# A change to a kernel

A Trainium2 kernel in raw Bass. Each change is traced through the code before it is run; then its result is given, and at the end why.

## The inputs

From the reference program:

~~~python
kernel_name = 'mk_macaron_d1_jaxref_r4_7f045b'
~~~

The reference program's inputs, by name, type and shape:

~~~text
L0_attn_hidden: float32 [8, 1024, 256]
L0_attn_Wk: float32 [64, 256]
L0_attn_Wv: float32 [64, 256]
L0_attn_Wq: float32 [64, 256]
L0_attn_Wo: float32 [256, 64]
L0_attn_ckw: float32 [64, 4]
L0_attn_ckb: float32 [64]
L0_attn_cvw: float32 [64, 4]
L0_attn_cvb: float32 [64]
L0_attn_cqw: float32 [64, 4]
L0_attn_cqb: float32 [64]
L0_attn_mW1: float32 [64, 64]
L0_attn_mW2: float32 [64, 64]
L0_attn_aW: float32 [64, 256]
L0_attn_ab: float32 [64]
L0_attn_eW: float32 [64, 256]
L0_attn_eb: float32 [64]
L0_attn_tW: float32 [64, 256]
L0_attn_tb: float32 [64]
L0_attn_norm_g: float32 [256]
L0_attn_gW: float32 [256, 256]
L0_attn_gb: float32 [256]
L0_ffn_gate_w: float32 [256, 8]
L0_ffn_w1: float32 [8, 256, 1024]
L0_ffn_w2: float32 [8, 1024, 256]
~~~

## The kernel

This version passes the check below. Parts that the changes do not touch are left out, as marked.

~~~python
from contextlib import ExitStack
import concourse.bass as bass
from concourse import mybir
F32 = mybir.dt.float32
F32R = mybir.dt.float32r
BF16 = mybir.dt.bfloat16
I32 = mybir.dt.int32
ALU = mybir.AluOpType
ACT = mybir.ActivationFunctionType
AX = mybir.AxisListType
P = 128
B, S, H = 8, 1024, 256
D = 64
# ... lines 14 to 17 left out
KH = H // P
E, F, CAP = 8, 1024, 320
SLOTS = E * CAP
ST = SLOTS // P
PAIRS = E // 2
PT = ST // PAIRS
TURNS = (PT + 1) // 2
KF = F // P
# ... lines 26 to 38 left out
class Router:
    def __init__(self, nc, sems, ctx, ps, t, name, tiles, blocks):
        def sb(n, shape, dt=F32):
            return ctx.enter_context(nc.sbuf_tensor(f"{name}_{n}", shape, dt))
# ... lines 43 to 55 left out
        self.table = ps[:, 2, 0:3 * ST]
        self.counts = [(ps[:, 1, 0:E * n], ps[:, 3, 0:E * n])] if blocks == 1 else [
            (ps[:, b, 0:E * n], ps[:, b, E * n:2 * E * n]) for b in (3, 0)]
# ... lines 59 to 70 left out
    def slots(self, dve, q, lg):
# ... lines 72 to 86 left out
        v.tensor_scalar(slot[:], rank[:], -float(CAP), float(E * CAP) - 1.0, ALU.mult, ALU.add).then_inc(chain, 1)
# ... lines 88 to 105 left out
        v.tensor_scalar(over[:], pos[:], float(CAP), BIG, ALU.is_gt, ALU.mult).then_inc(chain, 1)
# ... lines 107 to 116 left out
    def hots(self, dve, q):
        v, t, n = self.nc.vector, self.t, self.tiles
        hot, rows, pairs, shape = self.col_hot, self.row_hot, n // 2, [P, n // 2, ST, 2]
# ... lines 120 to 131 left out
        for i in range(pairs // 8):
            g, part = slice(8 * i, 8 * i + 8), [P, 8, P, 2]
            v.tensor_tensor(rows[:, g, :, :], bc(row[:, g, :, :], part), bc(two.unsqueeze(1), part),
# ... lines 135 to 164 left out
def route(nc, sems, ctx, ps, t, name, weights):
    router = Router(nc, sems, ctx, ps, t, name, NT, 1)
    with nc.Block() as block:
        @block.sync
        def _(sp):
            for u in Weights.UNITS:
                weights.load(sp, 0, u)
        @block.scalar
        def _(act):
            weights.first_high(act)
        @block.gpsimd
        def _(pool):
            pool.wait_ge(router.index_ready, 1)
            weights.gather(0)
        @block.vector
        def _(dve):
# ... lines 181 to 183 left out
            weights.first_low(dve)
        @block.tensor
        def _(pe):
            router.count(pe, 0)
            router.tabulate(pe, 0)
class Weights:
    UNITS = ("up", 0), ("up", 1), ("down", 0), ("down", 1)
    def __init__(self, nc, ctx, sems, t, name, rows_dram, passes_before):
        def sb(n, unit, dt):
            shape = [P, KH, F] if unit[0] == "up" else [P, KF, H]
            return ctx.enter_context(nc.sbuf_tensor(f"{name}_{n}_{unit[0]}{unit[1]}", shape, dt))
        self.nc, self.t, self.rows_dram, self.passes_before = nc, t, rows_dram, passes_before
        self.rows = t["rows"]
        self.gathered = [sems[f"pool_dma_gathered_{i}"] for i in range(PT)]
        self.raw = t["raw"]
        self.high = {u: sb("high", u, F32R) for u in self.UNITS}
        self.low = {u: sb("low", u, F32R) for u in self.UNITS}
        self.loaded = {u: sems[f"loaded_{u[0]}{u[1]}"] for u in self.UNITS}
        self.high_done = {u: sems[f"high_done_{u[0]}{u[1]}"] for u in self.UNITS}
        self.low_done = {u: sems[f"low_done_{u[0]}{u[1]}"] for u in self.UNITS}
    def load(self, sp, g, u):
        dram = self.t["w1" if u[0] == "up" else "w2"]
        sp.dma_start(self.raw[u][:], dram[bass.ds(g * 2 + u[1], 1), :, :].rearrange("o (k p) n -> p (o k) n", p=P)
                     ).then_inc(self.loaded[u], 16)
    def gather(self, g):
        for i in range(PT):
            j = g * PT + i
            self.nc.gpsimd.indirect_dma_start(self.rows[:, j, :], None, self.rows_dram,
                                              bass.IndirectOffsetOnAxis(self.t["gather_index"][:, j:j + 1], 0),
                                              bounds_check=TOK - 1, oob_is_err=False).then_inc(self.gathered[i], 16)
    def first_high(self, act):
        for u in self.UNITS:
            act.wait_ge(self.loaded[u], 16)
            for f in range(KF):
                self.nc.scalar.copy(self.piece(self.high, u, f), self.piece(self.raw, u, f)
                                    ).then_inc(self.high_done[u], 1)
    def low_piece(self, dve, g, u, f):
        dve.wait_ge(self.high_done[u], KF * g + f + 1)
        self.nc.vector.tensor_tensor(self.piece(self.low, u, f), self.piece(self.raw, u, f),
# ... lines 223 to 229 stand in the diff
        return w[u][:, :, f * P:(f + 1) * P] if u[0] == "up" else w[u][:, f:f + 1, :]
def experts(nc, sems, ctx, ps, t, name, weights, result_dram, x_copy=None, copied=None, later=None, spent=None):
    def sem(n):
        return sems[n]
    def sb(n, shape, dt=F32):
        return ctx.enter_context(nc.sbuf_tensor(f"{name}_{n}", shape, dt))
    UP, DOWN = Weights.UNITS[0:2], Weights.UNITS[2:4]
    rows, gathered, before = weights.rows, weights.gathered, weights.passes_before * PAIRS
    stats = sb("stats", [P, PT, 6])
    moments = sb("moments", [P, PT, 2])
    rstd = sb("rstd", [P, PT])
    var_eps = sb("var_eps", [P, PT])
    spare = sb("spare", [P, 1])
    normed = sb("normed", [P, PT, H])
    normedT = sb("normedT", [P, KH, PT * P])
    normedT_high, normedT_low = sb("normedT_high", [P, KH, PT * P], F32R), sb("normedT_low", [P, KH, PT * P], F32R)
    lg = sb("lg", [P, PT, E])
    lmax = sb("lmax", [P, PT])
# ... lines 248 to 255 stand in the diff
    moments_done = sem("moments_done")
    rstd_done = sem("rstd_done")
    var_done = sem("var_done")
    normed_ready = sem("normed_ready")
    turned = sem("turned")
    turned_copied = sem("turned_copied")
    turned_split = sem("turned_split")
    logits_done = sem("logits_done")
    lg_copied = sem("lg_copied")
    lmax_done = sem("lmax_done")
    lg_shifted = sem("lg_shifted")
    exp_done = sem("exp_done")
    den_done = sem("den_done")
    inv_done = sem("inv_done")
    prob_ready = sem("prob_ready")
# ... lines 271 to 281 stand in the diff
        def _(sp):
            for s in spent.values() if spent else ():
                sp.sem_clear(s)
            for i in range(PT):
                sp.wait_ge(gathered[i], 16 * (before + 1))
# ... lines 287 to 292 stand in the diff
                sp.dma_start(*x_copy).then_inc(copied, 16)
            units(1, DOWN)
            with sp.Fori(2, PAIRS) as g:
                units(g, Weights.UNITS)
            if later:
                for u in UP:
                    sp.wait_ge(weights.low_done[u], PAIRS * KF)
                for dst, src in later.loads:
                    sp.dma_start(dst, src).then_inc(later.loaded, 16)
                sp.wait_ge(scattered, 16 * ST)
                later.load_first(sp)
        @block.gpsimd
        def _(pool):
            def power_of(nth, n):
                pool.wait_ge(var_done, nth + 1)
                nc.gpsimd.tensor_tensor(rstd[:, n], var_eps[:, n], t["minus_half"][:, n], ALU.pow).then_inc(rstd_done, 1)
# ... lines 309 to 325 stand in the diff
            weights.gather(1)
            gathered_rows(1)
            weights.gather(2)
            power(1)
            gathered_rows(2)
            weights.gather(3)
            if copied is not None:
                pool.wait_ge(copied, 32)
            for g in range(PAIRS):
                if 0 < g < PAIRS - 1:
                    power(g + 1)
                scatter(g)
                if later and g == PAIRS - 2:
                    later.round_low(pool)
            pool.wait_ge(scattered, 16 * (weights.passes_before + 1) * ST)
        @block.vector
        def _(dve):
            v = nc.vector
            def norm_tiles(g, tiles):
                for i in tiles:
                    dve.wait_ge(gathered[i], 16 * (before + g + 1))
                    v.bn_stats(stats[:, i, :], rows[:, bass.ds(g * PT + i, 1), :].rearrange("p o h -> p (o h)")
                               ).then_inc(stats_done, 1)
                dve.wait_ge(stats_done, PT * g + tiles.stop)
# ... lines 350 to 352 left out
                dve.wait_ge(moments_done, PT * g + tiles.stop)
                n = slice(tiles.start, tiles.stop)
                v.tensor_scalar(var_eps[:, n], moments[:, n, 1], LN_EPS, None, ALU.add).then_inc(var_done, 1)
            def norm(g):
                norm_tiles(g, range(PT))
            def normalise_tiles(g, tiles, nth):
                dve.wait_ge(rstd_done, nth + 1)
                for i in tiles:
                    v.tensor_scalar(normed[:, i, :], rows[:, bass.ds(g * PT + i, 1), :].rearrange("p o h -> p (o h)"),
                                    moments[:, i, 0:1], rstd[:, i:i + 1], ALU.subtract,
                                    ALU.mult).then_inc(normed_ready, 1)
            def normalise(g):
                dve.wait_ge(turned, TURNS * g)
                normalise_tiles(g, range(PT), g + 1)
            def split_turned(g, i):
                dve.wait_ge(turned_copied, TURNS * g + i + 1)
                n = slice(TILES[i].start * P, TILES[i].stop * P)
                v.tensor_tensor(normedT_low[:, :, n], normedT[:, :, n], normedT_high[:, :, n].bitcast(F32),
                                ALU.subtract).then_inc(turned_split, 1)
            def shifted_logits(g):
                dve.wait_ge(logits_done, g + 1)
                v.tensor_copy(lg[:], ps[:, 5, 0:PT * E].rearrange("p (i e) -> p i e", e=E)).then_inc(lg_copied, 1)
                dve.wait_ge(lg_copied, g + 1)
                v.tensor_reduce(lmax[:], lg[:], AX.X, ALU.max).then_inc(lmax_done, 1)
                dve.wait_ge(lmax_done, g + 1)
                v.tensor_tensor(lg[:], lg[:], bc(lmax[:].unsqueeze(2), [P, PT, E]),
                                ALU.subtract).then_inc(lg_shifted, 1)
            def probability(g, first):
                dve.wait_ge(exp_done, g + 1)
# ... lines 382 to 388 stand in the diff
                dve.wait_ge(prob_ready, g + 1)
            def low_piece(g, u, f):
# ... lines 391 to 407 stand in the diff
                    low_piece(g + 1, UP[0], f)
            def pair(g, first, last):
                for f in range(KF):
# ... lines 411 to 451 stand in the diff
            pair(0, True, False)
            with dve.Fori(1, PAIRS - 1) as g:
                pair(g, False, False)
            pair(PAIRS - 1, False, True)
        @block.scalar
        def _(act):
            s = nc.scalar
            def high_piece(g, u, f):
                if f == 0:
                    act.wait_ge(weights.loaded[u], 16 * g + 16)
# ... lines 462 to 468 stand in the diff
                if i == 0 and not first:
                    act.wait_ge(up_done[1], KF * g)
                act.wait_ge(turned, TURNS * g + i + 1)
                n = slice(TILES[i].start * P, TILES[i].stop * P)
                src = ps[:, i % 2, 0:KH * (n.stop - n.start)].rearrange("p (k c) -> p k c", k=KH)
                s.copy(normedT[:, :, n], src)
                s.copy(normedT_high[:, :, n], src).then_inc(turned_copied, 1)
            def exponentials(g):
                act.wait_ge(lg_shifted, g + 1)
# ... lines 478 to 487 stand in the diff
                        turned_tiles(0, 2, True)
                    relu(g, 0, f, first)
                    if not first:
                        high_piece(g, DOWN[1], f)
                for f in range(KF):
                    relu(g, 1, f, first)
                    if f == 2:
                        exponentials(g)
                    if not last:
                        high_piece(g + 1, UP[0], f)
                if last and later:
                    later.round_high(act)
                if not last:
                    for f in range(KF):
                        high_piece(g + 1, UP[1], f)
                    for f in range(KF):
                        high_piece(g + 1, DOWN[0], f)
                    for i in range(TURNS):
                        turned_tiles(g + 1, i, False)
            turned_tiles(0, 0, True)
            turned_tiles(0, 1, True)
# ... lines 509 to 513 left out
        def _(pe):
            mm = nc.tensor.matmul
            def passes(dst, high_l, low_l, high_r, low_r, start, stop):
                mm(dst, high_l, high_r, start=start, stop=False)
                mm(dst, high_l, low_r, start=False, stop=False)
                return mm(dst, low_l, high_r, start=False, stop=stop)
            def logits(g, first):
# ... lines 521 to 523 left out
                for j in range(PT):
                    for k in range(KH):
                        last = mm(ps[:, 5, j * E:(j + 1) * E], normedT[:, k, j * P:(j + 1) * P], t["gate_w"][:, k, :],
                                  start=(k == 0), stop=(k == KH - 1))
                last.then_inc(logits_done, 1)
            def turn(g, i, first):
                tiles = TILES[i]
                if i == 2 or i == 0 and not first:
                    pe.wait_ge(turned_copied, TURNS * g + i // 2)
                for j in tiles:
                    pe.wait_ge(normed_ready, PT * g + j + 1)
                    for k in range(KH):
                        at = (k * len(tiles) + j - tiles.start) * P
                        last = nc.tensor.transpose(ps[:, i % 2, at:at + P], normed[:, j, k * P:(k + 1) * P],
                                                   t["ident"][:])
                last.then_inc(turned, 1)
            def up(g, i, first):
                pe.wait_ge(turned_split, TURNS * g + TURNS - 1 + i)
                for f in range(KF):
                    if first and i == 0 and f == 2:
                        turn(0, 2, True)
                    pe.wait_ge(weights.low_done[UP[i]], KF * g + f + 1)
                    if KF * i + f >= 3 or not first:
                        pe.wait_ge(relu_split, 2 * KF * g + KF * i + f - 2)
                    for k in range(KH):
                        m, n = slice(f * P, (f + 1) * P), slice(i * CAP, (i + 1) * CAP)
                        last = passes(ps[:, 2 + (KF * i + f) % 3, 0:CAP], weights.high[UP[i]][:, k, m],
# ... lines 551 to 581 stand in the diff
            with pe.Fori(1, PAIRS - 1) as g:
                pair(g, False, False)
            pair(PAIRS - 1, False, True)
def first_route(nc, sems, moe, ctx, ps, t, xT_dram, weights, x_copy, x_copied):
    def sem(n):
        return sems[n]
    def sb(n, shape, dt=F32):
        return ctx.enter_context(nc.sbuf_tensor(f"first_{n}", shape, dt))
    GROUP, BLOCK, FLIGHT, WIDE = 8, 32, 4, 32
    GROUPS, BLOCKS, PER = NT // GROUP, NT // BLOCK, BLOCK // GROUP
    router = Router(nc, moe, ctx, ps, t, "first", BLOCK, BLOCKS)
    xt = [sb(f"xt{i}", [P, KH, GROUP * P]) for i in range(FLIGHT)]
    along = [sb(f"along{i}", [P, 2, P]) for i in range(2)]
    stage, mean, gate_wide = sb("stage", [P, 4, P]), sb("mean", [P, E]), sb("gate_wide", [P, KH, WIDE])
    def logits_of(q):
        return ps[:, 4 + 2 * q:6 + 2 * q, :].rearrange("p a (n c) -> p (a n) c", c=WIDE)[:, :, 0:E]
    gate_loaded, consts = sem("gate_loaded"), sem("consts")
    loaded = [sem(f"loaded{i}") for i in range(FLIGHT)]
    mean_done, prepared = sem("mean_done"), sem("prepared")
    made, copied, placed = sem("made"), sem("copied"), sem("placed")
    loads = [(t["ident"][:], t["d_ident"]), (stage[:, 0, :], t["d_upper"]), (stage[:, 1, :], t["d_ones"]),
             (stage[:, 2, :], t["d_iota"]), (t["rank_of_expert"][:], t["d_rank"]), (t["partition"][:], t["d_partition"])]
    with nc.Block() as block:
        @block.sync
        def _(sp):
            sp.dma_start(t["gate_w"][:], t["d_gate_w"].rearrange("(k p) e -> p k e", p=P)).then_inc(gate_loaded, 16)
            sp.dma_start(stage[:, 3, :], t["d_mean_w"]).then_inc(gate_loaded, 16)
            for i in range(GROUPS):
                if i >= FLIGHT:
                    sp.wait_ge(made, i - FLIGHT + 1)
                sp.dma_start(xt[i % FLIGHT][:], xT_dram[:, i * GROUP * P:(i + 1) * GROUP * P].rearrange("(k p) n -> p k n", p=P)
                             ).then_inc(loaded[i % FLIGHT], 16)
            for u in Weights.UNITS:
                weights.load(sp, 0, u)
            sp.dma_start(x_copy[0][0], x_copy[1][0]).then_inc(x_copied, 16)
        @block.scalar
        def _(act):
            for dst, src in loads:
                act.dma_start(dst, src).then_inc(consts, 16)
            for i in range(GROUPS):
# ... lines 622 to 624 left out
                nc.scalar.copy(along[i % 2][:].rearrange("p h c -> p (h c)"), ps[:, i % 2, 0:2 * P]).then_inc(copied, 1)
            weights.first_high(act)
        @block.gpsimd
        def _(pool):
            pool.wait_ge(router.index_ready, 1)
            weights.gather(0)
        @block.vector
        def _(dve):
# ... lines 633 to 636 left out
            v.tensor_copy(mean[:], ps[:, 3, 0:E]).then_inc(prepared, 1)
# ... lines 638 to 654 left out
            weights.first_low(dve)
        @block.tensor
        def _(pe):
            mm = nc.tensor.matmul
            def products(i):
                pe.wait_ge(loaded[i % FLIGHT], 16 * (i // FLIGHT) + 16)
# ... lines 661 to 663 left out
                for k in range(KH):
                    for j in range(4):
                        last = mm(ps[j * WIDE:(j + 1) * WIDE, i % 2, 0:2 * P].rearrange("p (h c) -> p h c", h=2),
                                  gate_wide[:, k, :], x[:, k, :, j, :], start=(k == 0), stop=(k == KH - 1))
                last.then_inc(made, 1)
            def place(i):
                pe.wait_ge(copied, i + 1)
                for h in range(2):
                    at = i % 2 * 2 + h
                    last = nc.tensor.transpose(ps[:, 4 + i // 2, at * P:(at + 1) * P], along[i % 2][:, h, :], t["ident"][:])
                last.then_inc(placed, 1)
            pe.wait_ge(gate_loaded, 32)
            for k in range(KH):
                last = mm(ps[:, 3, 0:E], stage[:, 3, :], t["gate_w"][:, k, :], start=(k == 0), stop=(k == KH - 1))
# ... lines 678 to 690 left out
class AttentionInputs:
    def __init__(self, nc, ctx, sems, t, d):
        def sb(n, shape):
            return ctx.enter_context(nc.sbuf_tensor(f"att_{n}", shape, F32))
        stage, start, gate, x2T = (t["raw"][u][:].rearrange("p k n -> p (k n)") for u in Weights.UNITS)
        cols = KH * (3 * P + H + D)
# ... lines 697 to 700 left out
        self.w_high, self.w_low, self.w_o_high, self.w_o_low, self.mean_a, self.mean_e = (
            ctx.enter_context(nc.sbuf_tensor(f"att_{n}", shape, F32R)) for n, shape in (
                ("w_high", [P, KH, 3 * P + H + D]), ("w_low", [P, KH, 3 * P + H + D]), ("w_o_high", [P, H]),
                ("w_o_low", [P, H]), ("mean_a", [P, P]), ("mean_e", [P, P])))
        self.w = stage[:, 0:cols].rearrange("p (k n) -> p k n", k=KH)
        self.w_o = stage[:, cols:cols + H]
        self.means = [stage[:, cols + H + i * P:cols + H + (i + 1) * P] for i in range(2)]
# ... lines 708 to 710 left out
        self.b_g, self.norm_g = (start[:, 3 * D * B + i * H:3 * D * B + (i + 1) * H] for i in range(2))
        self.x_norm, self.x_res = (t["rows"][:, i * B:(i + 1) * B, :] for i in range(2))
# ... lines 713 to 715 left out
        self.loaded = sems["consts"]
# ... lines 717 to 725 left out
    def fold(self, dve):
        v = self.nc.vector
        dve.wait_ge(self.loaded, 16 * len(self.loads))
        w_gate = self.w[:, :, 3 * P:3 * P + H]
        v.tensor_tensor(w_gate, w_gate, bc(self.norm_g.unsqueeze(1), [P, KH, H]), ALU.mult).then_inc(self.folded, 1)
        v.tensor_tensor(self.b_g, self.b_g, self.norm_g, ALU.mult).then_inc(self.folded, 1)
    def round_high(self, act):
        act.wait_ge(self.folded, 2)
        for high, whole in ((self.w_high, self.w), (self.w_o_high, self.w_o), (self.mean_a, self.means[0]),
                            (self.mean_e, self.means[1])):
            self.nc.scalar.copy(high[:], whole).then_inc(self.rounded, 1)
    def round_low(self, pool):
        pool.wait_ge(self.rounded, 4)
        for high, low, whole in ((self.w_high, self.w_low, self.w), (self.w_o_high, self.w_o_low, self.w_o)):
            self.nc.gpsimd.tensor_tensor(low[:], whole, high[:].bitcast(F32), ALU.subtract).then_inc(self.rounded, 1)
    def load_first(self, sp):
        x = self.x1.rearrange("(b c t) h -> c t b h", b=B, t=CH)[0:1, :, :, :].rearrange("o t b h -> t (o b) h")
        for n, done in ((slice(0, B // 2), self.x_loaded), (slice(B // 2, B), self.x_loaded_late)):
            sp.dma_start(self.x_norm[:, n, :], x[:, n, :]).then_inc(done, 16)
def memory_attention(nc, sems, moe, ctx, ps, t, x_dram, out_dram, given):
    def sem(n):
        return sems[n]
    def sb(n, shape, dt=F32):
        return ctx.enter_context(nc.sbuf_tensor(f"att_{n}", shape, dt))
# ... lines 750 to 755 left out
    KV_COLS, QQ_COLS, AE_COLS, GT_COLS = slice(0, P), slice(P, 2 * P), slice(2 * P, 3 * P), slice(3 * P, 3 * P + H + D)
# ... lines 757 to 788 left out
    o_sq = squares[:].rearrange("p a b n -> p (a b n)")[:, 0:HALF * H].rearrange("p (b n) -> p b n", n=H)
# ... lines 790 to 814 left out
        sem(n) for n in ("state_made", "state_copied", "state_turned", "w2_copied", "gram_made", "gram_copied"))
    o_made, o_squared, o_meaned, o_rs_ready, gated_ready = (sem(n) for n in ("o_made", "o_squared", "o_meaned", "o_rs_ready", "gated_ready"))
    res_loaded, x2_ready, x2_stored, x2_turned, x2_turned_copied = (
        sem(n) for n in ("res_loaded", "x2_ready", "x2_stored", "x2_turned", "x2_turned_copied"))
# ... lines 819 to 822 left out
    def step_of(a, c):
        return a[bass.ds(c, 1), :, :, :].rearrange("o t b h -> t (o b) h")
    loads = given.loads
    A, BB, C, DD = (ps[:, 2 * i:2 * i + 2, :] for i in range(4))
# ... lines 827 to 829 left out
    def pair_of(s):
        return [(slice(q * D, (q + 1) * D), s // 2 * HALF + 2 * q + s % 2) for q in range(2)]
    with nc.Block() as block:
        @block.sync
        def _(sp):
            def load_res(c):
                sp.dma_start(x_res[:], step_of(x_v, c)).then_inc(res_loaded, 16)
            def store(c):
                sp.dma_start(step_of(out_v, c), x_res[:]).then_inc(x2_stored, 16)
            load_res(0)
            for n, s in moe.items():
                if not n.startswith("pool_dma"):
                    sp.sem_clear(s)
            with sp.Fori(0, NCH - 1) as c:
                sp.wait_ge(x2_ready, 2 * c + 2)
                store(c)
                sp.wait_ge(x2_stored, 16 * c + 16)
                sp.wait_ge(x2_turned, 2 * c + 2)
                load_res(c + 1)
            sp.wait_ge(x2_ready, 2 * NCH - 1)
            sp.wait_ge(x2_late, 1)
            store(NCH - 1)
            sp.wait_ge(x2_stored, 16 * NCH)
        @block.gpsimd
        def _(pool):
# ... lines 855 to 876 left out
            def first_norm(h):
                n = slice(h * HALF, (h + 1) * HALF)
# ... lines 879 to 890 left out
            def output_power(c, h):
                n = slice(h * HALF, (h + 1) * HALF)
                pool.wait_ge(o_meaned, 2 * c + h + 1)
                g.tensor_tensor(o_rs[:, n], o_mean[:, n], t["minus_half"][:, n], ALU.pow).then_inc(o_rs_ready, 1)
            def residual(c, par, h):
                n = slice(h * HALF, (h + 1) * HALF)
# ... lines 897 to 928 left out
        def _(dve):
# ... lines 930 to 935 left out
            def moments_of(c, batches):
# ... lines 937 to 943 left out
                n = slice(batches.start, batches.stop)
# ... lines 945 to 955 left out
            def split_turned(c):
                for h, src in enumerate((A, BB)):
                    dve.wait_ge(x_turned_copied, 2 * c + h + 1)
                    n = slice(h * HW, (h + 1) * HW)
                    v.tensor_tensor(xT_low[:, :, n], src, xT_high[:, :, n].bitcast(F32),
                                    ALU.subtract).then_inc(x_turned_split, 1)
# ... lines 962 to 1028 left out
            def gates(c, par, pairs, first):
                if not first:
                    dve.wait_ge(x2_ready, 2 * c - 2)
                for i in pairs:
                    dve.wait_ge(gate_made, 4 * c + i + 1)
                    src = A if i % 2 else BB
                    v.tensor_tensor(GATE[par][:, 2 * i:2 * i + 2, :], src[:, :, 0:H],
                                    bc(b_g[:].unsqueeze(1), [P, 2, H]), ALU.add)
                    v.tensor_tensor(theta_pre[:, 2 * i:2 * i + 2, :], src[:, :, H:H + D],
# ... lines 1038 to 1103 left out
            def output_mean(c, h):
                n = slice(h * HALF, (h + 1) * HALF)
                dve.wait_ge(o_squared, B * c + HALF * (h + 1))
                v.tensor_scalar(o_mean[:, n], o_sum[:, n], 1.0 / H, EPS, ALU.mult, ALU.add).then_inc(o_meaned, 1)
            def gated_output(c, par, h, src=DD):
                dve.wait_ge(o_rs_ready, 2 * c + h + 1)
                src = src.rearrange("p a (b n) -> p (a b) n", n=H)
                for b in range(HALF):
                    bb = h * HALF + b
                    last = v.scalar_tensor_tensor(GATE[par][:, bb, :], src[:, b, :], o_rs[:, bb:bb + 1],
                                                  GATE[par][:, bb, :], ALU.mult, ALU.mult)
                last.then_inc(gated_ready, 1)
            def logits(c):
                dve.wait_ge(lg_made, c + 1)
                v.tensor_copy(t["logits"][:].rearrange("p (b c) e -> p b c e", c=NCH)[:, :, bass.ds(c, 1), :],
                              C[:, 0, 0:B * E].rearrange("p (b o e) -> p b o e", o=1, e=E)).then_inc(lg_read, 1)
            def step(c, par, first, last, norm_too=True):
                if not last:
                    split_turned(c + 1)
# ... lines 1123 to 1169 left out
            split_turned(0)
# ... lines 1171 to 1193 left out
        def _(act):
            s = nc.scalar
            def turned(c, first, load=True):
                if not first:
                    act.wait_ge(gate_made, 4 * c)
                for h, src in enumerate((A, BB)):
# ... lines 1200 to 1202 left out
                    s.copy(xT_high[:, :, h * HW:(h + 1) * HW], src).then_inc(x_turned_copied, 1)
# ... lines 1204 to 1302 left out
            def output_norms(c, first, h, src=DD):
# ... lines 1304 to 1308 left out
                o = src.rearrange("p a (b n) -> p (a b) n", n=H)
# ... lines 1310 to 1313 left out
            def result_turned(c, h, src=DD):
                act.wait_ge(x2_turned, 2 * c + h + 1)
                s.copy(x2T[:, :, h * HW:(h + 1) * HW], src).then_inc(x2_turned_copied, 1)
# ... lines 1317 to 1375 left out
        def _(pe):
            mm = nc.tensor.matmul
            def turn_x(c, first):
                for h, dst in enumerate((A, BB)):
# ... lines 1380 to 1387 left out
            def passes(dst, high_l, low_l, high_r, low_r, start, stop):
                mm(dst, high_l, high_r, start=start, stop=False)
                mm(dst, high_l, low_r, start=False, stop=False)
                return mm(dst, low_l, high_r, start=False, stop=stop)
            def project_half(h, dst, cols):
                n = slice(h * HW, (h + 1) * HW)
                for k in range(KH):
                    last = passes(dst[:, h, :], w_high[:, k, cols], w_low[:, k, cols], xT_high[:, k, n],
# ... lines 1396 to 1408 left out
            def rates(c):
                pe.wait_ge(ae_split, c + 1)
                pe.wait_ge(q_copied, c + 1)
                for dst, w in ((BB, mean_a), (A, mean_e)):
                    for h in range(2):
                        n = slice(h * HW, (h + 1) * HW)
                        mm(dst[:, h, :], w[:], sig_high[:, n], start=True, stop=False)
                        last = mm(dst[:, h, :], w[:], sig_low[:, n], start=False, stop=True)
                    last.then_inc(rates_made, 1)
            def gates(c, pairs, logits_too):
                for i in pairs:
# ... lines 1420 to 1426 left out
                    for j in range(2):
                        b = 2 * i + j
                        n = slice(b * CH, (b + 1) * CH)
                        for k in range(KH):
                            last = passes(dst[:, j, 0:H + D], xT_high[:, k, n], xT_low[:, k, n],
# ... lines 1432 to 1439 left out
            def score(par, dst):
                for b in range(B):
                    last = mm(wide(dst)[:, b, :], KV[par][0:D, b, :], Q[0:D, b, :], start=True, stop=True)
# ... lines 1443 to 1451 left out
            def hidden(c, par, first):
# ... lines 1453 to 1457 left out
                for b in range(B):
                    last = mm(wide(C)[:, b, :], KV[par][0:D, b, :], state[par][0:D, b, 0:2 * D], start=True, stop=True)
# ... lines 1460 to 1466 left out
            def residual(c, par):
                pe.wait_ge(hid_turned_copied, c + 1)
                pe.wait_ge(gram_copied, c + 1)
                for b in range(B):
                    last = mm(wide(C)[:, b, :], KV[par][:, b, :], read_w[:, b, :], start=True, stop=True)
                last.then_inc(res_made, 1)
            def second_hidden(c, par, first):
# ... lines 1474 to 1478 left out
                for b in range(B):
                    for rows in (slice(0, D), slice(D, P)):
                        mm(wide(DD)[rows, b, :], state[par][:, b, rows], QAB[:, b, :], start=True, stop=False)
                    for rows in (slice(0, D), slice(D, P)):
                        last = mm(wide(DD)[rows, b, :], grad_w1[:, b, :], P1[:, b, :], start=False, stop=True)
                last.then_inc(pre2_made, 1)
            def second_scores(c, par):
                pe.wait_ge(hid2_ready, c + 1)
                for b in range(B):
                    last = mm(wide(DD)[:, b, :], KV[par][0:D, b, :], hid2[0:D, b, :], start=True, stop=True)
                last.then_inc(hh_made, 1)
            def retrieve(c, par):
                pe.wait_ge(hid2_ab_ready, c + 1)
                pe.wait_ge(p2_ready, c + 1)
                for s in range(HALF):
                    for rows, b in pair_of(s):
                        mm(paired[rows, s, :], state[par][:, b, 2 * D:3 * D], hid2_ab[:, b, :], start=True, stop=False)
                    for rows, b in pair_of(s):
                        last = mm(paired[rows, s, :], grad_w2[:, b, :], P2[:, b, :], start=False, stop=True)
                last.then_inc(ret_made, 1)
            def new_state(c, par):
# ... lines 1500 to 1503 left out
                for b in range(B):
                    dst = wide(C)[:, b, :]
                    mm(dst, MIX[:, b, :], state[par][:, b, D:3 * D], start=True, stop=False, skip_group_check=True)
                    mm(dst[:, 0:D], KM[:, b, :, :].rearrange("p a n -> p (a n)"), grad_w1[:, b, :],
                       start=False, stop=False, skip_group_check=True)
                    last = mm(dst[:, D:P], hid_m[:, b, :, :].rearrange("p a n -> p (a n)"), grad_w2[:, b, :],
# ... lines 1510 to 1515 left out
            def gram(n):
                pe.wait_ge(consts, 16 * len(loads))
                pe.wait_ge(w2_copied, n + 1)
                for b in range(B):
                    w2 = read_w[D:P, b, D:P]
                    last = mm(C[0:D, 0, b * D:(b + 1) * D], w2, w2, start=True, stop=True)
                last.then_inc(gram_made, 1)
            def outputs(c, h, dst=DD):
# ... lines 1524 to 1527 left out
                for s in range(2 * h, 2 * h + 2):
                    for high, w, start, stop in ((retrieved_high, w_o_high, True, False),
                                                 (retrieved_high, w_o_low, False, False),
                                                 (retrieved_low, w_o_high, False, True)):
                        for rows, b in pair_of(s):
                            last = mm(dst[:, b % HALF // 2, (b % 2) * H:(b % 2 + 1) * H], high[rows, s, :],
                                      w[rows, :], start=start, stop=stop)
# ... lines 1535 to 1556 left out
            def logits(c, batches):
                for b in batches:
                    for k in range(KH):
                        last = mm(C[:, 0, b * E:(b + 1) * E], x2T[:, k, b * CH:(b + 1) * CH], t["gate_c"][:, k, :],
# ... lines 1561 to 1636 left out
def build(nc, d):
    with ExitStack() as sems, ExitStack() as first_sems, ExitStack() as whole:
        def keep(n, shape, dt=F32):
            return whole.enter_context(nc.sbuf_tensor(n, shape, dt))
        ps = whole.enter_context(nc.psum_tensor("ps", [P, 8, 512], F32))
        t = {
# ... lines 1643 to 1649 left out
            "w1": d["w1"], "w2": d["w2"], "rows": keep("weights_rows", [P, ST, H]),
            "raw": {u: keep(f"weights_raw_{u[0]}{u[1]}", [P, KH, F] if u[0] == "up" else [P, KF, H])
                    for u in Weights.UNITS},
# ... lines 1653 to 1655 left out
        x1 = nc.dram_tensor("x1", (TOK, H), F32, kind="Internal").ap()
        first = Semaphores(nc, first_sems, "first_")
# ... lines 1658 to 1662 left out
        with ExitStack() as outer:
            weights = Weights(nc, outer, moe, t, "weights1", d["x"], 0)
            with ExitStack() as ctx:
                first_route(nc, first, moe, ctx, ps[:], t, d["xT"], weights, x_copy, x_copied)
            with ExitStack() as ctx:
                experts(nc, moe, ctx, ps[:], t, "moe1", weights, x1, (x_copy[0][1], x_copy[1][1]), x_copied,
                        given, first)
        first_sems.close()
        with ExitStack() as ctx:
            memory_attention(nc, att, moe, ctx, ps[:], t, x1, d["out"], given)
        with ExitStack() as outer:
            weights = Weights(nc, outer, moe, t, "weights2", d["out"], 1)
            with ExitStack() as ctx:
                route(nc, moe, ctx, ps[:], t, "route2", weights)
            with ExitStack() as ctx:
                experts(nc, moe, ctx, ps[:], t, "moe2", weights, d["out"])
def kernel(**inputs):
# ... lines 1680 to 1683 left out
    x = a["hidden"].reshape(TOK, H)
# ... lines 1685 to 1688 left out
    low = np.arange(P) >= D
    arrays = {
# ... lines 1691 to 1704 left out
        "upper": np.triu(np.ones((P, P), f)), "ones": np.ones((P, P), f), "mean_w": np.full((P, P), 1.0 / H, f),
        "mean_a": np.where(low, 0.0, 1.0 / D).astype(f)[:, None] * np.ones((1, P), f),
        "mean_e": np.where(low, 1.0 / D, 0.0).astype(f)[:, None] * np.ones((1, P), f),
        "fold": np.concatenate([eye[:D, :D]] * 2, 0), "fold_low": np.concatenate([0 * eye[:D, :D], eye[:D, :D]], 0),
        "minus_i": np.broadcast_to(-eye[:D, None, :D], (D, B, D)),
        "ab_start": np.where(low, 0.0, 1.0).astype(f)[:, None],
# ... lines 1711 to 1714 left out
    d["out"] = nc.dram_tensor("out_x", (TOK, H), F32, kind="ExternalOutput").ap()
    build(nc, d)
    r = run_bass_kernel_spmd(nc, [{"in_" + k: v for k, v in arrays.items()}], core_ids=[0])
    return r.results[0]["out_x"].reshape(B, S, H)
~~~

## The check

Each version is built for the chip and then run in the instruction-level simulator with its race detector on. The run must end, and the outputs must be finite and agree with the reference within bounds. A version can fail by a data race, a semaphore race, a deadlock, NaN or inf, wrong values, a read of memory that it has not written, or a refusal by the build. The simulator fills memory that was never written with NaN and refuses most reads of bytes that still belong to an earlier tile.

## Change 1, to the kernel above

~~~diff
--- before.py
+++ after.py
@@ -223,7 +223,7 @@
                                      self.piece(self.high, u, f).bitcast(F32),
                                      ALU.subtract).then_inc(self.low_done[u], 1)
     def first_low(self, dve):
-        for u in self.UNITS[0:3]:
+        for u in self.UNITS[0:2]:
             for f in range(KF):
                 self.low_piece(dve, 0, u, f)
     def piece(self, w, u, f):
@@ -248,8 +248,9 @@
     ex = sb("ex", [P, PT, E])
     den = sb("den", [P, PT])
     prob = sb("prob", [P, PT])
-    hidden_high = [sb(f"hidden_high{i}", [P, KF, i * D + CAP], F32R) for i in range(2)]
-    hidden_low = [sb(f"hidden_low{i}", [P, KF, i * D + CAP], F32R) for i in range(2)]
+    WHOLE, SHARED = [slice(0, 2 * P), slice(D, CAP)], [slice(2 * P, CAP), slice(0, D)]
+    hidden_high, hidden_low = ([sb(f"hidden_{n}{i}", [P, KF, 2 * P], F32R) for i in range(2)] for n in ("high", "low"))
+    shared = [sb(f"shared{i}", [P, KF, D]) for i in range(2)]
     TILES = range(0, 2), range(2, 3), range(3, PT)
     FIRST = TILES[1].stop
     stats_done = sem("stats_done")
@@ -271,11 +272,12 @@
     up_done = [sem(f"up_done{i}") for i in range(2)]
     relu_done = sem("relu_done")
     relu_split = sem("relu_split")
-    y_done = [sem(f"y_done{i}") for i in range(2)]
+    y_done = sem("y_done0")
     y_read = sem("y_read")
-    padded = sem("padded")
+    shared_done = sem("padded")
     scattered = sem("pool_dma_scattered")
-    YS = [[(0, 0, P, 0), (1, 0, P, P), (2, 0, D, 2 * P)], [(2, D, D, 0), (3, 0, P, P), (4, 0, P, 2 * P)]]
+    MIDDLE, YS = 2, [[0, 1], [3, 4]]
+    ORDER = [MIDDLE] + YS[0] + YS[1]
     NY = len(YS[0])
     with nc.Block() as block:
         @block.sync
@@ -287,6 +289,8 @@
             def units(g, some):
                 for u in some:
                     sp.wait_ge(weights.low_done[u], g * KF)
+                    if u in DOWN:
+                        sp.wait_ge(y_done, PT * (g - 1) + 1)
                     weights.load(sp, g, u)
             units(1, UP)
             if x_copy is not None:
@@ -309,17 +313,15 @@
             def power(g):
                 power_of(g + 1, slice(0, PT))
             def scatter(g):
-                for i in range(PT):
+                for n, i in enumerate(ORDER):
                     j = g * PT + i
-                    pool.wait_ge(y_read, 2 * NY * g + (i + 1 if i < 2 else i + 2))
+                    pool.wait_ge(y_read, PT * g + n + 1)
                     nc.gpsimd.indirect_dma_start(result_dram,
                                                  bass.IndirectOffsetOnAxis(t["scatter_index"][:, j:j + 1], 0),
                                                  rows[:, j, :], None,
                                                  bounds_check=TOK - 1, oob_is_err=False).then_inc(scattered, 16)
             power_of(0, slice(0, FIRST))
             power_of(1, slice(FIRST, PT))
-            nc.gpsimd.memset(hidden_high[1][:, :, 0:D].bitcast(F32), 0.0).then_inc(padded, 1)
-            nc.gpsimd.memset(hidden_low[1][:, :, 0:D].bitcast(F32), 0.0).then_inc(padded, 1)
             def gathered_rows(g):
                 for i in range(PT):
                     pool.wait_ge(gathered[i], 16 * (before + g + 1))
@@ -382,7 +384,7 @@
                 v.tensor_reduce(den[:], ex[:], AX.X, ALU.add).then_inc(den_done, 1)
                 dve.wait_ge(den_done, g + 1)
                 if not first:
-                    dve.wait_ge(y_read, 2 * NY * g)
+                    dve.wait_ge(y_read, PT * g)
                 v.reciprocal(prob[:], den[:]).then_inc(inv_done, 1)
                 dve.wait_ge(inv_done, g + 1)
                 v.tensor_scalar(prob[:], prob[:], 0.5, None, ALU.mult).then_inc(prob_ready, 1)
@@ -391,17 +393,18 @@
                 weights.low_piece(dve, g, u, f)
             def low_hidden(g, i, f):
                 dve.wait_ge(relu_done, 2 * KF * g + KF * i + f + 1)
-                v.scalar_tensor_tensor(hidden_low[i][:, f, i * D:], ps[:, 2 + (KF * i + f) % 3, 0:CAP], 0.0,
-                                       hidden_high[i][:, f, i * D:].bitcast(F32), ALU.max,
+                v.scalar_tensor_tensor(hidden_low[i][:, f, :], ps[:, 2 + (KF * i + f) % 3, WHOLE[i]], 0.0,
+                                       hidden_high[i][:, f, :].bitcast(F32), ALU.max,
                                        ALU.subtract).then_inc(relu_split, 1)
-            def finish(g, i, j):
-                tile, p0, n, _ = YS[i][j]
-                dve.wait_ge(y_done[i], NY * g + j + 1)
-                r = rows[p0:p0 + n, bass.ds(g * PT + tile, 1), :].rearrange("p o h -> p (o h)")
-                v.scalar_tensor_tensor(r, ps[p0:p0 + n, 6 + (NY * i + j) % 2, 0:H],
-                                       prob[p0:p0 + n, tile:tile + 1], r, ALU.mult,
+            def finish(g, n):
+                tile = ORDER[n]
+                dve.wait_ge(y_done, PT * g + n + 1)
+                r = rows[:, bass.ds(g * PT + tile, 1), :].rearrange("p o h -> p (o h)")
+                v.scalar_tensor_tensor(r, ps[:, 6 + n % 2, 0:H], prob[:, tile:tile + 1], r, ALU.mult,
                                        ALU.add).then_inc(y_read, 1)
-            def beside_up(g, i, f, last):
+            def beside_up(g, i, f, first, last):
+                if first and i == 0 and f < KF - 3:
+                    low_piece(g, DOWN[0], f + 3)
                 if i == 0:
                     low_piece(g, DOWN[1], f)
                 elif not last:
@@ -411,41 +414,45 @@
                     if first and f == 2:
                         split_turned(0, 2)
                     low_hidden(g, 0, f)
-                    beside_up(g, 0, f, last)
+                    beside_up(g, 0, f, first, last)
                 for f in range(KF):
                     low_hidden(g, 1, f)
                     if f == 0:
                         shifted_logits(g)
                     elif f == 3:
                         probability(g, first)
-                    beside_up(g, 1, f, last)
+                    beside_up(g, 1, f, first, last)
                 if last and later:
                     later.fold(dve)
                 if not last:
                     norm(g + 1)
-                finish(g, 0, 0)
+                finish(g, 0)
                 if not last:
                     normalise(g + 1)
-                finish(g, 0, 1)
+                finish(g, 1)
                 if not last:
                     for f in range(KF):
                         low_piece(g + 1, UP[1], f)
-                finish(g, 0, 2)
+                finish(g, 2)
                 if last:
-                    for j in range(NY):
-                        finish(g, 1, j)
+                    finish(g, 3)
+                    finish(g, 4)
                     return
                 for f in range(KF // 2):
                     low_piece(g + 1, DOWN[0], f)
-                for j in range(NY):
-                    finish(g, 1, j)
-                    split_turned(g + 1, j)
-                    if j == 0:
-                        for f in range(KF // 2, KF):
-                            low_piece(g + 1, DOWN[0], f)
+                split_turned(g + 1, 0)
+                finish(g, 3)
+                split_turned(g + 1, 1)
+                for f in range(KF // 2, KF):
+                    low_piece(g + 1, DOWN[0], f)
+                finish(g, 4)
+                split_turned(g + 1, 2)
             norm_tiles(0, range(0, FIRST))
+            low_piece(0, DOWN[0], 0)
+            low_piece(0, DOWN[0], 1)
             normalise_tiles(0, range(0, FIRST), 0)
             norm_tiles(0, range(FIRST, PT))
+            low_piece(0, DOWN[0], 2)
             split_turned(0, 0)
             split_turned(0, 1)
             normalise_tiles(0, range(FIRST, PT), 1)
@@ -462,7 +469,7 @@
                 if u[0] == "up":
                     act.wait_ge(up_done[u[1]], KF * (g - 1) + f + 1)
                 elif f == 0:
-                    act.wait_ge(y_done[u[1]], NY * g)
+                    act.wait_ge(y_done, PT * (g - 1) + 3 + 2 * u[1])
                 s.copy(weights.piece(weights.high, u, f), weights.piece(weights.raw, u, f)
                        ).then_inc(weights.high_done[u], 1)
             def turned_tiles(g, i, first):
@@ -478,10 +485,11 @@
                 s.activation(ex[:], lg[:], ACT.Exp).then_inc(exp_done, 1)
             def relu(g, i, f, first):
                 if f == 0 and not first:
-                    act.wait_ge(y_done[i], NY * g)
+                    act.wait_ge(y_done, PT * (g - 1) + 3 + 2 * i)
                 act.wait_ge(up_done[i], KF * g + f + 1)
-                s.activation(hidden_high[i][:, f, i * D:], ps[:, 2 + (KF * i + f) % 3, 0:CAP],
-                             ACT.Relu).then_inc(relu_done, 1)
+                src = ps[:, 2 + (KF * i + f) % 3, :]
+                s.activation(shared[i][:, f, :], src[:, SHARED[i]], ACT.Relu).then_inc(shared_done, 1)
+                s.activation(hidden_high[i][:, f, :], src[:, WHOLE[i]], ACT.Relu).then_inc(relu_done, 1)
             def pair(g, first, last):
                 for f in range(KF):
                     if first and f == 2:
@@ -551,31 +559,43 @@
                                       weights.low[UP[i]][:, k, m], normedT_high[:, k, n], normedT_low[:, k, n],
                                       k == 0, k == KH - 1)
                     last.then_inc(up_done[i], 1)
-            def down(g, i, j, first):
+            def middle(g):
+                pe.wait_ge(shared_done, 2 * KF * (g + 1))
+                pe.wait_ge(y_read, PT * g)
+                for i in range(2):
+                    pe.wait_ge(weights.loaded[DOWN[i]], 16 * g + 16)
+                for f in range(KF):
+                    for i in range(2):
+                        last = mm(ps[i * D:(i + 1) * D, 6, 0:H], shared[i][:, f, :], weights.raw[DOWN[i]][:, f, :],
+                                  start=(f == 0), stop=(f == KF - 1))
+                last.then_inc(y_done, 1)
+            def down(g, i, j):
+                n = 1 + NY * i + j
                 if j == 0:
                     pe.wait_ge(weights.low_done[DOWN[i]], KF * g + KF)
                     pe.wait_ge(relu_split, 2 * KF * g + KF * (i + 1))
-                if i == 1 and j == 0 and first:
-                    pe.wait_ge(padded, 2)
-                if not first or NY * i + j >= 2:
-                    pe.wait_ge(y_read, 2 * NY * g + NY * i + j - 1)
-                _, p0, n, c0 = YS[i][j]
-                c = slice(c0, c0 + p0 + n)
+                if n >= 2:
+                    pe.wait_ge(y_read, PT * g + n - 1)
+                c = slice(j * P, (j + 1) * P)
                 for f in range(KF):
-                    last = passes(ps[0:p0 + n, 6 + (NY * i + j) % 2, 0:H], hidden_high[i][:, f, c],
-                                  hidden_low[i][:, f, c], weights.high[DOWN[i]][:, f, :],
-                                  weights.low[DOWN[i]][:, f, :], f == 0, f == KF - 1)
-                last.then_inc(y_done[i], 1)
+                    last = passes(ps[:, 6 + n % 2, 0:H], hidden_high[i][:, f, c], hidden_low[i][:, f, c],
+                                  weights.high[DOWN[i]][:, f, :], weights.low[DOWN[i]][:, f, :], f == 0, f == KF - 1)
+                last.then_inc(y_done, 1)
             def pair(g, first, last):
                 up(g, 0, first)
                 logits(g, first)
                 up(g, 1, first)
-                for j in range(NY):
-                    down(g, 0, j, first)
-                for j in range(NY):
-                    down(g, 1, j, first)
-                    if not last:
-                        turn(g + 1, j, False)
+                middle(g)
+                down(g, 0, 0)
+                down(g, 0, 1)
+                if not last:
+                    turn(g + 1, 0, False)
+                down(g, 1, 0)
+                if not last:
+                    turn(g + 1, 1, False)
+                down(g, 1, 1)
+                if not last:
+                    turn(g + 1, 2, False)
             turn(0, 0, True)
             turn(0, 1, True)
             pair(0, True, False)
~~~

### Trace

1. The hunks in order.
 - `first_low`: units 0:3 become 0:2, so `low` of DOWN[0] for pair 0 leaves the routing block.
 - Buffers: `hidden_high/low` become [P, 8, 256]; new `shared[0..1]` [P, 8, 64] fp32; slices `WHOLE`, `SHARED`.
 - Semaphores: one `y_done` (name y_done0), `shared_done` (name padded), `ORDER` = [2,0,1,3,4].
 - SP `units`: extra `y_done` wait for DOWN loads.
 - Pool: scatter order and counts; two memsets removed.
 - DVE: `probability`, `low_hidden`, `finish`, `beside_up`, `pair`, prologue.
 - ACT: `high_piece`, `relu`.
 - PE: new `middle` (bank 6), `down` (banks 6, 7), `pair`.

2. Shapes. A pair has 640 slots in 5 tiles. Expert 0 owns slots 0..319: tiles 0, 1 and the first 64 rows of tile 2. Expert 1 owns the other 64 rows of tile 2, then tiles 3, 4. `SHARED` is 256:320 and 0:64; `WHOLE` is 0:256 and 64:320, both 256 wide. `down` uses `c = slice(j * P, (j + 1) * P)`, inside 256; n = 1..4 maps to tiles 0,1,3,4 in `ORDER`, with experts 0,0,1,1. The indices agree. SBUF falls: 8·(320+384)·2·4 = 45056 bytes per partition before, 32768 + 4096 = 36864 after.

3. Who writes DOWN[0] `low` for pair 0? The prologue runs pieces 0, 1, then 2; `beside_up` with `first and i == 0 and f < KF - 3` runs f+3 = 3..7 for f = 0..4. That is 8 pieces, each once. Each waits for `high_done` of f+1, and `first_high` in the earlier block still rounds all four units. `down(0,0,0)` waits `low_done[DOWN[0]] >= 8`. Closed.

4. Is `middle` legal? It is fp32 by fp32: `shared[i][:, f, :]` is [128,64], `weights.raw[DOWN[i]][:, f, :]` is [128,256], and the output is partitions 0:64 or 64:128 of bank 6. Two accumulation groups are open at once in one bank. The Trainium skill says, in its PSUM page, that `first_mm` clears bits per bank and 32-partition quadrant, so groups in different quadrants are independent; 0..63 and 64..127 share no quadrant. Each output's column tile follows from its start partition, and both rows of tiles use the full K=128, so the row-tile collision does not arise. The raw layout has hidden unit f·128+p on partition p, the layout of `up`'s output in piece f. Only the last matmul increments `y_done`; the Trainium skill's TensorE page states that matmuls complete in program order, so expert 0's half is covered.

5. Who fills `shared` before `middle(g)`? Each `relu` writes `shared[i][:, f, :]` with `shared_done` +1: 16 per pair. `pe.wait_ge(shared_done, 2 * KF * (g + 1))` asks 16, 32, 64 for g = 0, 1, 3. Raw of pair g: `loaded[DOWN[i]] >= 16 * g + 16` for both. Could the next `relu` overwrite too soon? At f = 0 it waits `y_done >= 5(g-1)+3+2i`; the counts of a pair are middle 1, downs 2,3,4,5. So for g = 1, 3 covers `middle(0)` and both expert 0 downs, 5 covers expert 1's. Closed for `shared`, `hidden_high` and, through `finish` earlier on DVE, `hidden_low`.

6. Can the raw weights be reloaded under `middle`? The load of g into DOWN waits `low_done[u] >= 8g` and `y_done >= 5(g-1)+1`, which is `middle(g-1)` complete. g=1: 1; g=3: 11. For the attention loads at the end, SP waits only for UP `low_done`. The list `loads` is left out, but the printed destinations of this early work, `w`, `w_o`, `means`, `b_g`, `norm_g`, lie in the first two raw buffers, UP, which `middle` does not read. `gate` and `x2T`, in raw DOWN, are used in the next block. No conflict is shown.

7. `up` banks 2..4: `relu` now reads twice. The second activation carries `relu_done`, on a strict FIFO engine, and the first also has its own semaphore. Does PE reuse the bank before the first read ends? PE waits `relu_split`, raised by DVE after `relu_done`, behind both reads. `low_hidden` reads the same bank only after `relu_done`, so ACT and DVE do not meet there.

8. Banks 6 and 7: n = 0..4 use 6,7,6,7,6. `middle(g)` waits `y_read >= 5g`, so all earlier reads are over, which also frees 7 for n=1 without a wait. n=2 waits 5g+1 (n=0 read), n=3 waits 5g+2 (n=1 read), n=4 waits 5g+3 (n=2 read). `finish(g,n)` waits `y_done >= 5g+n+1`. Only PE increments `y_done`, only DVE `y_read`. Closed.

9. Deadlock in a middle trip, g=1. PE: middle, down 1, down 2 (needs `finish(1,0)`), turn(2,0), down 3, turn(2,1), down 4, turn(2,2). DVE: norm(2), finish 0, normalise(2), finish 1, UP[1] lows, finish 2, four DOWN[0] lows, split 0, finish 3, split 1, four lows, finish 4, split 2. turn(2,0) needs normalise(2), which precedes finish 1 and waits `turned >= 6`, already reached, and power(2). Pool reaches power(2) after scatter(0), whose highest wait is `y_read >= 5`, reached in pair 0. DOWN[0] lows need ACT's high pieces, which need `y_done >= 8` (down 2, before turn) and the load, which needs middle(1). Split 0 needs ACT's copy, which follows those and turn(2,0). down 3 needs `y_read >= 7`, finish 1. down 4 needs 8, finish 2. turn(2,2) needs `turned_copied >= 7`, the copy of turn(2,0). No cycle appears.

10. Ends. In pair 0, `units(1, DOWN)` waits for `y_done >= 1`; middle(0) needs only the first load, so SP proceeds. `split_turned(0, 2)` and turn(0,2) keep their places, and the added lows need only old counts. In the last pair no turns or norms run; finishes 0..4 match five increments, and `scatter(3)` ends on 20.

11. Overwrites of weights. `high_piece(g+1, DOWN[0])` waits 5g+3, both readers of DOWN[0] done; `high_piece(g, DOWN[1])` waits 5(g-1)+5. DOWN[0] lows of g+1 come after finish(g,2), which waits 5g+3. Removed memsets fed the zero padding, which no operand now reads; their wait in `down` is gone too. Attention clears the semaphores whose names do not start with `pool_dma`, padded and y_done0 included, so these start the second pass at zero.

12. Scatter waits `5g + n + 1` for tile `ORDER[n]`, the count of that very `finish`. The prob rewrite waits `y_read >= 5g`.

13. The riskiest new access is `middle` reading raw DOWN weights that SP reloads; `sp.wait_ge(y_done, PT * (g - 1) + 1)` closes it. No fault was found, so the forecast is a pass, with a remainder for the unseen lines.

Verdict before the run: it passes the check (chance of passing: 89 in 100).

### Result

The version passed the check. It also gave the right result on a Trainium2 chip.

## Why change 1 passed

A near version failed with a data race:

~~~text
PsumBankConflict: PSUM bank conflict (core 0): DVE READ(ps) and the earlier Activation READ(ps) both use PSUM bank 2, partitions 0-31, and nothing orders them: the earlier instruction is Activation instruction #52 and engine DVE is only synchronized with Activation instructions through #51.
Prior Instruction I-1358 : ACT Activation out=[dt.float32@moe1_shared0_set:[[512, 128], [1, 64]]] in=[dt.float32@ps_set+1280:[[4096, 128], [1, 64]], 0, 1, 0] func=ActivationFunctionType.Relu  update:S[moe_padded]++1
[cut]
~~~

From that version to this one:

~~~diff
--- before.py
+++ after.py
@@ -489,6 +489,6 @@
                 act.wait_ge(up_done[i], KF * g + f + 1)
                 src = ps[:, 2 + (KF * i + f) % 3, :]
+                s.activation(shared[i][:, f, :], src[:, SHARED[i]], ACT.Relu).then_inc(shared_done, 1)
                 s.activation(hidden_high[i][:, f, :], src[:, WHOLE[i]], ACT.Relu).then_inc(relu_done, 1)
-                s.activation(shared[i][:, f, :], src[:, SHARED[i]], ACT.Relu).then_inc(shared_done, 1)
             def pair(g, first, last):
                 for f in range(KF):
@@ -554,5 +554,4 @@
                     if KF * i + f >= 3 or not first:
                         pe.wait_ge(relu_split, 2 * KF * g + KF * i + f - 2)
-                        pe.wait_ge(shared_done, 2 * KF * g + KF * i + f - 2)
                     for k in range(KH):
                         m, n = slice(f * P, (f + 1) * P), slice(i * CAP, (i + 1) * CAP)
~~~

The easiest break was a PSUM bank that ACT now reads twice. `relu` first copies `src[:, SHARED[i]]` into `shared[i]`, then `src[:, WHOLE[i]]` into `hidden_high[i]`. DVE's `low_hidden` reads the same bank after `relu_done` alone.

The order inside `relu` keeps it right: `relu_done` sits on the later activation, and ACT is a strict FIFO, so the signal lies behind both reads. The Trainium skill's PSUM page decides the rule: two engines on one bank and quadrant collide, reads against reads included.

The near version put `relu_done` on the first activation and the shared read after it. Its message names that read, `ps_set+1280`: 2·512 + 256, bank 2, first shared column, the output being `moe1_shared0_set`. DVE is synchronized only through #51; the shared read is #52. The DVE reader is likely `low_hidden(0, 0, 0)`, since the message does not name it beyond a DVE read of `ps`. The order of the passing version also lets PE reuse a bank on `relu_split` alone, where the near version had PE wait on `shared_done` as well; that extra wait did not order DVE's read.

Elsewhere, `middle` opens two groups in bank 6, but on partitions 0:64 and 64:128, which share no quadrant, and `y_done` holds back the raw reloads. The chip result was right for this version; the near version on a chip was not run.

The trace in hindsight. Step 7 decided it: `relu_done` is carried by the second activation, behind both reads, so `low_hidden` never meets ACT in a bank. The near version's conflict confirms that this order is what protects it.

Step 10 is false in "middle(0) needs only the first load": `middle(0)` also waits for `shared_done` at 2·8·1 = 16, as step 5 says. Its conclusion stands, since those 16 come from `relu` in pair 0. The other counts, 45056 and 36864 bytes and the `y_done` thresholds, recompute as written.

Step 6 rested partly on the left-out `loads` list. The pass settles the doubt for the simulated run, and the chip result was right.

To carry over. When a change adds a second read of a PSUM bank on one engine, check that another engine's wait for the bank covers the last of those reads, as when its semaphore sits on that read, because two engines reading one bank and quadrant also collide.
